# Input load moved into the constants phase, layer-norm statistics split between VectorE and ScalarE by slabs, and reordered start-up in the attention sum

A Trainium2 kernel in raw Bass, reviewed for correctness before it was run.

## The reference

~~~python
import numpy as np
import jax
import jax.numpy as jnp
def _softmax(x, axis=-1):
    return jax.nn.softmax(x, axis=axis)
def _gelu(x):
    return jax.nn.gelu(x, approximate=True)
def _silu(x):
    return jax.nn.silu(x)
def _sigmoid(x):
    return jax.nn.sigmoid(x)
def _layernorm(x, axis=-1, eps=1e-05):
    m = jnp.mean(x, axis=axis, keepdims=True)
    v = jnp.var(x, axis=axis, keepdims=True)
    return (x - m) / jnp.sqrt(v + eps)
def _scatter_add(tgt, idx, src, axis=0):
    return tgt.at[idx].add(src)
def _segment_sum(src, seg, n):
    return jax.ops.segment_sum(src, seg, n)
kernel_name = 'mk_gnn_ffn_d1_gnn_r8_45f413'
def setup_inputs(seed: int=0):
    np.random.seed(seed)
    _w = jnp.asarray
    def _rec_inputs():
        import jax
        import jax.numpy as jnp
        _gk = jax.random.key(seed)
        x = -8.776e-05 + 1 * jax.random.normal(jax.random.fold_in(_gk, 1), (6250, 256), jnp.float32)
        src = jax.random.randint(jax.random.fold_in(_gk, 2), (200000,), 0, 6250, jnp.int32)
        dst = jnp.minimum((6250 * jax.random.uniform(jax.random.fold_in(_gk, 3), (200000,)) ** 2.0).astype(jnp.int32), 49999)
        _o = jnp.argsort(dst, stable=True)
        src = src[_o]
        dst = dst[_o]
        return (x, src, dst)
    x, src, dst = _rec_inputs()
    def _L0_gnn_setup():
        import jax, jax.numpy as jnp
        import numpy as np
        N = 2500
        E = 40000
        HID = 256
        HEADS = 8
        HD = HID // HEADS
        key = jax.random.key(seed)
        ks = jax.random.split(key, 12)
        scale = 1.0 / np.sqrt(HID).astype(np.float32)
        def lin_w(k):
            return jax.random.normal(k, (HID, HID), jnp.float32) * scale
        def lin_b(k):
            return jax.random.normal(k, (HID,), jnp.float32) * 0.01
        return {'h': jax.random.normal(ks[0], (N, HID), jnp.float32), 'Wq': lin_w(ks[1]), 'bq': lin_b(ks[2]), 'Wk': lin_w(ks[3]), 'bk': lin_b(ks[4]), 'Wv': lin_w(ks[5]), 'bv': lin_b(ks[6]), 'Wo': lin_w(ks[7]), 'bo': lin_b(ks[8]), 'rows': jax.random.randint(ks[9], (E,), 0, N), 'cols': jax.random.randint(ks[10], (E,), 0, N)}
    _L0_gnn_all = _L0_gnn_setup()
    _L0_gnn_in = {k: v for k, v in _L0_gnn_all.items() if k in ('Wq', 'bq', 'Wk', 'bk', 'Wv', 'bv', 'Wo', 'bo')}
    del _L0_gnn_all
    def _L0_ffn_setup():
        import jax, jax.numpy as jnp
        import numpy as np
        B, N, D = (16, 512, 256)
        NUM_EXPERTS, TOP_K, HEADS = (4, 2, 4)
        N_EDGES = 131072
        LN_EPS = 1e-05
        def _layernorm(x, g, b):
            mu = x.mean(-1, keepdims=True)
            var = ((x - mu) ** 2).mean(-1, keepdims=True)
            return (x - mu) * jax.lax.rsqrt(var + LN_EPS) * g + b
        def _forward(x, edge_index, W_gat, att_src, att_dst, b_gat, ln_gamma, ln_beta, W1, b1, W2, b2):
            Bc, Nc, Dc = x.shape
            M = Bc * Nc
            x_flat = x.reshape(M, Dc)
            h = (x_flat @ W_gat).reshape(M, HEADS, NUM_EXPERTS)
            loops = jnp.arange(M, dtype=edge_index.dtype)
            src = jnp.concatenate([edge_index[0], loops])
            dst = jnp.concatenate([edge_index[1], loops])
            a_src = (h * att_src).sum(-1)
            a_dst = (h * att_dst).sum(-1)
            e = jax.nn.leaky_relu(a_src[src] + a_dst[dst], negative_slope=0.2)
            e_max = jax.ops.segment_max(e, dst, num_segments=M)
            ee = jnp.exp(e - e_max[dst])
            denom = jax.ops.segment_sum(ee, dst, num_segments=M)
            alpha = ee / (denom[dst] + 1e-16)
            msg = h[src] * alpha[:, :, None]
            agg = jax.ops.segment_sum(msg, dst, num_segments=M).reshape(M, HEADS * NUM_EXPERTS) + b_gat
            scores = _layernorm(agg, ln_gamma, ln_beta).reshape(M, HEADS, NUM_EXPERTS).mean(1)
            scores = scores.reshape(Bc, Nc, NUM_EXPERTS)
            topk_s, topk_i = jax.lax.top_k(scores, TOP_K)
            w = jax.nn.softmax(topk_s, axis=-1)
            out = jnp.zeros_like(x)
            for ei in range(NUM_EXPERTS):
                g = jnp.where(topk_i == ei, w, 0.0).sum(-1)
                hh = jax.nn.gelu(x @ W1[ei] + b1[ei], approximate=False)
                out = out + g[..., None] * (hh @ W2[ei] + b2[ei])
            return out
        key = jax.random.key(seed)
        ks = jax.random.split(key, 8)
        s = 0.05
        return {'x': jax.random.normal(ks[0], (B, N, D), jnp.float32), 'W_gat': jax.random.normal(ks[1], (D, HEADS * NUM_EXPERTS), jnp.float32) * s, 'att_src': jax.random.normal(ks[2], (HEADS, NUM_EXPERTS), jnp.float32) * s, 'att_dst': jax.random.normal(ks[3], (HEADS, NUM_EXPERTS), jnp.float32) * s, 'b_gat': jnp.zeros((HEADS * NUM_EXPERTS,), jnp.float32), 'ln_gamma': jnp.ones((HEADS * NUM_EXPERTS,), jnp.float32), 'ln_beta': jnp.zeros((HEADS * NUM_EXPERTS,), jnp.float32), 'W1': jax.random.normal(ks[4], (NUM_EXPERTS, D, 2 * D), jnp.float32) * s, 'b1': jnp.zeros((NUM_EXPERTS, 2 * D), jnp.float32), 'W2': jax.random.normal(ks[5], (NUM_EXPERTS, 2 * D, D), jnp.float32) * s, 'b2': jnp.zeros((NUM_EXPERTS, D), jnp.float32), 'edge_index': jax.random.randint(ks[6], (2, N_EDGES), 0, B * N, jnp.int32)}
    _L0_ffn_all = _L0_ffn_setup()
    _L0_ffn_in = {k: v for k, v in _L0_ffn_all.items() if k in ('W_gat', 'att_src', 'att_dst', 'b_gat', 'ln_gamma', 'ln_beta', 'W1', 'b1', 'W2', 'b2', 'edge_index')}
    del _L0_ffn_all
    return {'x': x, 'src': src, 'dst': dst, 'L0_gnn_Wq': _L0_gnn_in['Wq'], 'L0_gnn_bq': _L0_gnn_in['bq'], 'L0_gnn_Wk': _L0_gnn_in['Wk'], 'L0_gnn_bk': _L0_gnn_in['bk'], 'L0_gnn_Wv': _L0_gnn_in['Wv'], 'L0_gnn_bv': _L0_gnn_in['bv'], 'L0_gnn_Wo': _L0_gnn_in['Wo'], 'L0_gnn_bo': _L0_gnn_in['bo'], 'L0_ffn_W_gat': _L0_ffn_in['W_gat'], 'L0_ffn_att_src': _L0_ffn_in['att_src'], 'L0_ffn_att_dst': _L0_ffn_in['att_dst'], 'L0_ffn_b_gat': _L0_ffn_in['b_gat'], 'L0_ffn_ln_gamma': _L0_ffn_in['ln_gamma'], 'L0_ffn_ln_beta': _L0_ffn_in['ln_beta'], 'L0_ffn_W1': _L0_ffn_in['W1'], 'L0_ffn_b1': _L0_ffn_in['b1'], 'L0_ffn_W2': _L0_ffn_in['W2'], 'L0_ffn_b2': _L0_ffn_in['b2'], 'L0_ffn_edge_index': _L0_ffn_in['edge_index']}
def reference(x, src, dst, L0_gnn_Wq, L0_gnn_bq, L0_gnn_Wk, L0_gnn_bk, L0_gnn_Wv, L0_gnn_bv, L0_gnn_Wo, L0_gnn_bo, L0_ffn_W_gat, L0_ffn_att_src, L0_ffn_att_dst, L0_ffn_b_gat, L0_ffn_ln_gamma, L0_ffn_ln_beta, L0_ffn_W1, L0_ffn_b1, L0_ffn_W2, L0_ffn_b2, L0_ffn_edge_index):
    import jax
    import jax.numpy as jnp
    def _L0_gnn_ref(h, Wq, bq, Wk, bk, Wv, bv, Wo, bo, rows, cols):
        import jax, jax.numpy as jnp
        import numpy as np
        N = 2500
        E = 40000
        HID = 256
        HEADS = 8
        HD = HID // HEADS
        n = h.shape[0]
        scaling = HD ** (-0.5)
        q = (h @ Wq + bq).reshape(n, HD, HEADS) * scaling
        k = (h @ Wk + bk).reshape(n, HD, HEADS)
        v = (h @ Wv + bv).reshape(n, HD, HEADS)
        s = jnp.einsum('edh,edh->eh', q[rows], k[cols])
        m = jax.ops.segment_max(s, rows, num_segments=n)
        e = jnp.exp(s - m[rows])
        z = jax.ops.segment_sum(e, rows, num_segments=n)
        attn = e / z[rows]
        out = jax.ops.segment_sum(attn[:, None, :] * v[cols], rows, num_segments=n)
        return out.reshape(n, -1) @ Wo + bo
    def _L0_ffn_ref(x, W_gat, att_src, att_dst, b_gat, ln_gamma, ln_beta, W1, b1, W2, b2, edge_index):
        import jax, jax.numpy as jnp
        import numpy as np
        B, N, D = (16, 512, 256)
        NUM_EXPERTS, TOP_K, HEADS = (4, 2, 4)
        N_EDGES = 131072
        LN_EPS = 1e-05
        def _layernorm(x, g, b):
            mu = x.mean(-1, keepdims=True)
            var = ((x - mu) ** 2).mean(-1, keepdims=True)
            return (x - mu) * jax.lax.rsqrt(var + LN_EPS) * g + b
        def _forward(x, edge_index, W_gat, att_src, att_dst, b_gat, ln_gamma, ln_beta, W1, b1, W2, b2):
            Bc, Nc, Dc = x.shape
            M = Bc * Nc
            x_flat = x.reshape(M, Dc)
            h = (x_flat @ W_gat).reshape(M, HEADS, NUM_EXPERTS)
            loops = jnp.arange(M, dtype=edge_index.dtype)
            src = jnp.concatenate([edge_index[0], loops])
            dst = jnp.concatenate([edge_index[1], loops])
            a_src = (h * att_src).sum(-1)
            a_dst = (h * att_dst).sum(-1)
            e = jax.nn.leaky_relu(a_src[src] + a_dst[dst], negative_slope=0.2)
            e_max = jax.ops.segment_max(e, dst, num_segments=M)
            ee = jnp.exp(e - e_max[dst])
            denom = jax.ops.segment_sum(ee, dst, num_segments=M)
            alpha = ee / (denom[dst] + 1e-16)
            msg = h[src] * alpha[:, :, None]
            agg = jax.ops.segment_sum(msg, dst, num_segments=M).reshape(M, HEADS * NUM_EXPERTS) + b_gat
            scores = _layernorm(agg, ln_gamma, ln_beta).reshape(M, HEADS, NUM_EXPERTS).mean(1)
            scores = scores.reshape(Bc, Nc, NUM_EXPERTS)
            topk_s, topk_i = jax.lax.top_k(scores, TOP_K)
            w = jax.nn.softmax(topk_s, axis=-1)
            out = jnp.zeros_like(x)
            for ei in range(NUM_EXPERTS):
                g = jnp.where(topk_i == ei, w, 0.0).sum(-1)
                hh = jax.nn.gelu(x @ W1[ei] + b1[ei], approximate=False)
                out = out + g[..., None] * (hh @ W2[ei] + b2[ei])
            return out
        return _forward(x, edge_index, W_gat, att_src, att_dst, b_gat, ln_gamma, ln_beta, W1, b1, W2, b2)
    x = x + _L0_gnn_ref(_layernorm(x, axis=-1), L0_gnn_Wq, L0_gnn_bq, L0_gnn_Wk, L0_gnn_bk, L0_gnn_Wv, L0_gnn_bv, L0_gnn_Wo, L0_gnn_bo, src, dst)
    x = x + _L0_ffn_ref(_layernorm(x, axis=-1)[None], L0_ffn_W_gat, L0_ffn_att_src, L0_ffn_att_dst, L0_ffn_b_gat, L0_ffn_ln_gamma, L0_ffn_ln_beta, L0_ffn_W1, L0_ffn_b1, L0_ffn_W2, L0_ffn_b2, L0_ffn_edge_index)[0]
    return x
_drawn_inputs = setup_inputs
def setup_inputs(seed=0):
    import zlib
    import numpy as np
    out = dict(_drawn_inputs(seed))
    spreads = {'L0_ffn_b_gat': (0.0, 0.1),
     'L0_ffn_ln_gamma': (1.0, 0.2),
     'L0_ffn_ln_beta': (0.0, 0.1),
     'L0_ffn_b1': (0.0, 0.1),
     'L0_ffn_b2': (0.0, 0.1)}
    factors = {'L0_gnn_bq': 5.684, 'L0_gnn_bk': 8.0}
    for name, (base, spread) in spreads.items():
        noise = np.random.default_rng([zlib.crc32(name.encode()), seed]).standard_normal(out[name].shape)
        drawn = base * np.exp(spread * noise) if base else spread * noise
        out[name] = jnp.asarray(drawn.astype(out[name].dtype))
    for name, factor in factors.items():
        out[name] = (out[name] * factor).astype(out[name].dtype)
    return out
~~~

## The kernel before

This version passed the check below.

Parts that the change does not touch are left out, as marked.

~~~python
from contextlib import ExitStack
import concourse.bass as bass
from concourse import mybir
F32 = mybir.dt.float32
BF16 = mybir.dt.bfloat16
I32 = mybir.dt.int32
ALU = mybir.AluOpType
ACT = mybir.ActivationFunctionType
AX = mybir.AxisListType
PE, DVE = mybir.EngineType.PE, mybir.EngineType.DVE
P = 128
N = 6250
D = 256
NB = 50
NPAD = NB * P
FULL = N // P
REST = N - FULL * P
EPS = 1e-5
LOWEST = -1.0e38
HEADS = 8
HD = D // HEADS
GH = 4
EX = 4
GROW = GH * EX + GH
FF = 512
U = 10
BLOCKS = 49
KEYS_HI = 64
FAR = float(1 << 20)
PAD_KEY = KEYS_HI * P - 1
SHIFT = 8
STEP = (1 << SHIFT) // P
HALF = 8
# ... lines 34 to 41 left out
ATT = Edges("att", 200000, 1568, 13, 128)
GAT = Edges("gat", 131072 + BLOCKS * P, 1088, 12, 100)
H = 8
TH = H * STEP
assert TH * HEADS == P and ATT.items % (2 * H) == 0
GI = 12
GT = GI * STEP
assert GAT.items == 2 * GI * (NB // 2)
class Region:
    def __init__(self, nc, tag):
        self.nc, self.tag, self.ctx, self.sems = nc, tag, ExitStack(), []
    def __enter__(self):
        return self
    def __exit__(self, *e):
        if self.sems and e[0] is None:
            self.nc.clear_and_free_semaphores(self.sems)
            self.nc.all_engine_barrier()
        return self.ctx.__exit__(*e)
    def sb(self, name, shape, dt=F32):
        return self.ctx.enter_context(self.nc.sbuf_tensor(f"{self.tag}_{name}", shape, dt))
    def ps(self, name, shape, dt=F32):
        return self.ctx.enter_context(self.nc.psum_tensor(f"{self.tag}_{name}", shape, dt))
    def sem(self, name):
        self.sems.append(self.nc.alloc_semaphore(f"{self.tag}_{name}"))
        return self.sems[-1]
class Chain:
    def __init__(self, eng, sem, n=0):
        self.eng, self.sem, self.n = eng, sem, n
    def inc(self, instruction):
        instruction.then_inc(self.sem, 1)
        self.n += 1
    def wait(self):
        self.eng.wait_ge(self.sem, self.n)
def item_blocks(nc, engine, item_block, n, count):
    return nc.values_load_multi_w_load_instructions(item_block[:, bass.ds(n, count)], engines=(engine,), min_val=0, max_val=BLOCKS - 1)[1]
def quad_one_hots(v, hot, iota4, keys, tiles):
    shape = [P, tiles // 4, iota4.shape[1], 4]
    return v.tensor_tensor(hot, iota4.unsqueeze(1).to_broadcast(shape), keys.rearrange("p (q j) -> p q j", j=4).unsqueeze(2).to_broadcast(shape), ALU.is_equal)
def bc(ap, shape):
    return ap.to_broadcast(shape)
def constants(nc, c):
    with Region(nc, "const") as r:
        made = r.sem("const_made")
        iota_i = r.sb("iota_i", [P, P], I32)
        col_i = r.sb("col_i", [P, 1], I32)
        with nc.Block() as block:
            @block.gpsimd
            def _(e):
                e.memset(c["ident"][:], 0.0).then_inc(made, 1)
                e.iota(iota_i[:], pattern=[[1, P]], base=0, channel_multiplier=0).then_inc(made, 1)
                e.iota(col_i[:], pattern=[[1, 1]], base=0, channel_multiplier=1).then_inc(made, 1)
                e.wait_ge(made, 3)
                e.affine_select(out=c["ident"][:], in_=c["ident"][:], compare_op=ALU.not_equal, fill=1.0,
                                base=0, pattern=[[-1, P]], channel_multiplier=1).then_inc(made, 1)
                e.tensor_copy(c["iota"][:], iota_i[:]).then_inc(made, 1)
                e.tensor_copy(c["col"][:], col_i[:]).then_inc(made, 1)
                e.wait_ge(made, 6)
def normalise(nc, tag, x_sb, xc, rstd, load=None):
    with Region(nc, tag) as r:
        mean = r.sb("mean", [P, NB])
        sq = r.sb("sq", [P, NB // 5, D])
        x_loaded, stat, squared, root = r.sem("x_loaded"), r.sem("stat"), r.sem("squared"), r.sem("root")
        with nc.Block() as block:
            @block.sync
            def _(e):
                if load is not None:
                    e.wait_ge(stat, 1)
                    e.dma_start(x_sb[:, 0:FULL, :], load[0:FULL * P, :].rearrange("(b p) d -> p b d", p=P)).then_inc(x_loaded, 16)
                    e.dma_start(x_sb[0:REST, FULL, :], load[FULL * P:N, :]).then_inc(x_loaded, 16)
                    e.wait_ge(x_loaded, 32)
            @block.vector
            def _(v):
                ch = Chain(v, stat)
                if load is not None:
                    ch.inc(v.memset(x_sb[:, FULL:NB, :], 0.0))
                    v.wait_ge(x_loaded, 32)
                ch.inc(v.tensor_reduce(mean[:], x_sb[:], AX.X, ALU.add))
                ch.wait()
                ch.inc(v.tensor_scalar(mean[:], mean[:], 1.0 / D, None, ALU.mult))
                ch.wait()
                ch.inc(v.tensor_tensor(xc[:], x_sb[:], bc(mean[:].unsqueeze(2), [P, NB, D]), ALU.subtract))
                ch.wait()
                for b in range(0, NB, NB // 5):
                    half = slice(b, b + NB // 5)
                    ch.inc(v.tensor_tensor(sq[:], xc[:, half, :], xc[:, half, :], ALU.mult))
                    ch.wait()
                    ch.inc(v.tensor_reduce(rstd[:, half], sq[:], AX.X, ALU.add))
                    ch.wait()
                v.tensor_scalar(rstd[:], rstd[:], 1.0 / D, EPS, ALU.mult, ALU.add).then_inc(squared, 1)
                v.wait_ge(root, 1)
                ch.inc(v.reciprocal(rstd[:], rstd[:]))
                ch.wait()
            @block.scalar
            def _(a):
                a.wait_ge(squared, 1)
                a.activation(rstd[:], rstd[:], ACT.Sqrt).then_inc(root, 1)
def project(nc, c, xc, rstd, w, q_sb, kv):
    with Region(nc, "proj") as r:
        W = r.sb("W", [P, 2, 3 * D])
        brow = r.sb("brow", [P, 3 * D])
        stage = r.sb("stage", [P, 2, D])
        xT = r.sb("xT", [P, 2, D])
        rows = r.sb("rows", [P, 2, 2 * D])
        psT = [r.ps(f"psT{i}", [P, D]) for i in range(2)]
        psqk = [r.ps(f"psqk{i}", [P, 2 * D]) for i in range(2)]
        psv = [r.ps(f"psv{i}", [P, D]) for i in range(2)]
        w_loaded, w_ready = r.sem("w_loaded"), r.sem("w_ready")
        staged, turned, xT_ready = r.sem("staged"), r.sem("turned"), r.sem("xT_ready")
        multiplied, biased = r.sem("multiplied"), r.sem("biased")
        stored, rows_free = r.sem("stored"), r.sem("rows_free")
        with nc.Block() as block:
            @block.sync
            def _(s):
                for i, n in enumerate("qkv"):
                    s.dma_start(W[:, :, i * D:(i + 1) * D], w["W" + n].rearrange("(c p) n -> p c n", p=P)).then_inc(w_loaded, 16)
                    s.dma_start(brow[:, i * D:(i + 1) * D], w["b" + n].partition_broadcast(P)).then_inc(w_loaded, 16)
                s.sem_inc(rows_free, 2)
                with s.Fori(0, NB // U) as it:
                    for k in range(U):
                        n = it * U + k
                        s.wait_ge(biased, n + 3)
                        for i in range(2):
                            s.dma_start(kv[i][bass.ds(n * P, P), :], rows[:, k % 2, i * D:(i + 1) * D]).then_inc(stored, 16)
                        s.wait_ge(stored, n * 32 + 32)
                        s.sem_inc(rows_free, 1)
            @block.scalar
            def _(a):
                def put_stage(n, k):
                    a.wait_ge(turned, n + 1)
                    a.activation(stage[:, k % 2, :], xc[:, n, :], ACT.Copy, scale=rstd[:, bass.ds(n, 1)]).then_inc(staged, 1)
                a.sem_inc(xT_ready, 2)
                with a.Fori(0, NB // U) as it:
# ... lines 174 to 205 left out
            def _(v):
                v.wait_ge(w_loaded, 96)
                v.tensor_scalar(W[:, :, 0:D], W[:, :, 0:D], HD ** -0.5, None, ALU.mult)
                v.tensor_scalar(brow[:, 0:D], brow[:, 0:D], HD ** -0.5, None, ALU.mult).then_inc(w_ready, 1)
                v.wait_ge(w_ready, 1)
                v.sem_inc(biased, 2)
# ... lines 212 to 219 left out
def sort_edges(nc, c, g, key_tile, idx_tile, key_flat, sorted_rows, first):
    with Region(nc, g.name + "_sort") as r:
# ... lines 222 to 257 left out
        with nc.Block() as block:
# ... lines 259 to 268 left out
            def _(e):
# ... lines 270 to 272 left out
                e.memset(blank[:].rearrange("p (j f) -> p j f", f=4)[:, :, 2:3], -1.0).then_inc(filled, 1)
                e.memset(tri[:], 1.0).then_inc(made, 1)
                e.memset(triT[:], 1.0).then_inc(made, 1)
                e.memset(pay[0][:], 0.0).then_inc(made, 1)
                e.memset(pay[1][:], 0.0).then_inc(made, 1)
                e.memset(zero[:], 0.0).then_inc(made, 1)
                e.wait_ge(made, 5)
                e.affine_select(out=tri[:], in_=tri[:], compare_op=ALU.is_gt, fill=0.0, base=0,
                                pattern=[[-1, P]], channel_multiplier=1).then_inc(made, 1)
                e.affine_select(out=triT[:], in_=triT[:], compare_op=ALU.is_gt, fill=0.0, base=0,
                                pattern=[[1, P]], channel_multiplier=-1).then_inc(made, 1)
                e.wait_ge(made, 7)
            @block.vector
            def _(v):
# ... lines 287 to 296 left out
                v.wait_ge(split, 2)
                v.tensor_tensor(hi_f[:], key[:], lo[:, 0:g.tiles], ALU.subtract).then_inc(split, 1)
                v.wait_ge(split, 3)
                v.tensor_scalar(hi[:, 0:g.tiles], hi_f[:], 1.0 / P, None, ALU.mult).then_inc(split, 1)
                v.wait_ge(split, 4)
                with v.Fori(0, g.tiles // (2 * HALF)) as it:
# ... lines 303 to 308 left out
            def _(t):
                t.sem_inc(counted, 2)
                t.wait_ge(made, 7)
                t.matmul(ps_count[:], zero[:], tri[:], start=True, stop=True, skip_group_check=True)
                with t.Fori(0, g.tiles // (2 * HALF)) as it:
# ... lines 314 to 320 left out
        with Region(nc, g.name + "_sort") as r2, nc.Block() as block:
            done, based = r2.sem("start_done"), r2.sem("based")
            @block.vector
            def _(v):
                ch = Chain(v, done)
                ch.inc(v.tensor_copy(prefix[:], ps_count[:]))
                ch.wait()
                ch.inc(v.memset(start[:], 0.0))
                ch.wait()
                ch.inc(v.tensor_tensor_scan(prefix[:], prefix[:], start[:], 0.0, ALU.add, ALU.add))
                ch.wait()
                ch.inc(v.tensor_scalar(total[:, 0:1], prefix[:, P - 1:P], float(STEP * P - 1), None, ALU.add))
                ch.wait()
                ch.inc(v.tensor_copy(whole[:], total[:, 0:1]))
                ch.wait()
                ch.inc(v.tensor_scalar(whole[:], whole[:], SHIFT, SHIFT, ALU.logical_shift_right, ALU.logical_shift_left))
                ch.wait()
                ch.inc(v.tensor_copy(total[:, 2:3], whole[:]))
                ch.inc(v.tensor_scalar(total[:, 3:4], c["col"][0:KEYS_HI, :], float(BLOCKS), FAR, ALU.is_ge, ALU.mult))
# ... lines 340 to 351 left out
        with Region(nc, g.name + "_rank") as r3, nc.Block() as block:
# ... lines 353 to 358 left out
            LOOPS = g.tiles // (2 * HALF)
# ... lines 360 to 461 left out
def unpack(nc, c, g, sorted_rows, first, key_line, lo_line, idx, lo, item_block):
    C, T = g.chunks, g.chunk
# ... lines 464 to 533 left out
def attention_scores(nc, c, g, idx, lo_line, item_block, q_sb, k_rows, scores):
    LOOPS = g.items // (2 * H)
    with Region(nc, "score") as r:
# ... lines 537 to 550 left out
        with nc.Block() as block:
# ... lines 552 to 628 left out
            def _(v):
                def compare(h, m):
                    v.wait_ge(row_loaded[h], (m - h) * 8 + 16)
                    v.tensor_scalar(hot[h][:], hot[h][:], c["col"][:, 0:1], None, ALU.is_equal).then_inc(hot_ready, 1)
                def reduce(n, k):
                    v.wait_ge(multiplied, n + 1 + H)
                    i = k % H
                    v.tensor_reduce(s_tile[k // H][:, i * STEP:(i + 1) * STEP, :], prod[k % 2][:].rearrange("p (t d h) -> p t h d", t=STEP, h=HEADS),
                                    AX.X, ALU.add).then_inc(reduced, 1)
                def body(it, last=False):
                    for k in range(2 * H):
# ... lines 640 to 642 left out
                        if k > 1:
                            v.wait_ge(reduced, n - 1)
                        v.tensor_tensor(prod[k % 2][:], k_got[i][:], ps_q[k % 2][:], ALU.mult).then_inc(multiplied, 1)
                        if k:
                            if i == 1:
# ... lines 648 to 658 left out
def segment_softmax(nc, c, g, heads, scores, key_line, probs):
    R, W = g.chunk, g.chunks * P
    with Region(nc, g.name + "_softmax") as r:
# ... lines 662 to 673 left out
        with nc.Block() as block:
# ... lines 675 to 701 left out
            def _(v):
# ... lines 703 to 708 left out
                ch.inc(v.tensor_tensor(cut[:], key[:, 0:W + 1], key[:, 1:W + 2], ALU.is_equal))
                ch.wait()
                ch.inc(v.tensor_scalar(cut[:], cut[:], -1.0, -LOWEST, ALU.add, ALU.mult))
                ch.wait()
                for i in range(2):
                    fwd = i == 0
# ... lines 715 to 717 left out
                    for h in range(heads):
                        src = s[:, h, :] if fwd else f[:, h, :]
                        ch.inc(v.tensor_tensor_scan(run(back[:]), edge, run(src), LOWEST, ALU.add, ALU.max))
                        ch.wait()
                        ch.inc(v.tensor_copy(ends[0:R, 0, h:h + 1], back[:, W - 1:W] if fwd else back[:, 0:1]))
                        ch.wait()
                    ch.inc(v.tensor_reduce(carry[:, 0:1], edge, AX.X, ALU.min))
                    ch.wait()
                    v.tensor_copy(ends[0:R, 1, 0:heads], carry[:, 0:1].to_broadcast([R, heads])).then_inc(sent, 1)
                    v.wait_ge(turned, 2 * i + 1)
                    ch.inc(v.tensor_copy(back[0:heads, 0:R], ps_ends[0:heads, 1, 0:R]))
                    ch.inc(v.memset(over[:], LOWEST))
                    ch.wait()
                    to = over[0:heads, 1:R + 1] if fwd else over[0:heads, 0:R][:, ::-1]
                    v.tensor_tensor_scan(to, run(back[0:heads, 0:R]), run(ps_ends[0:heads, 0, 0:R]), LOWEST, ALU.add, ALU.max).then_inc(sent, 1)
                    v.wait_ge(turned, 2 * i + 2)
                    ch.inc(v.tensor_copy(carry[:], ps_carry[0:R, 0:heads]))
                    ch.wait()
                    for h in range(heads):
                        src = s[:, h, :] if fwd else f[:, h, :]
                        ch.inc(v.tensor_tensor_scan(run(f[:, h, :]), edge, run(src), carry[:, h:h + 1], ALU.add, ALU.max))
                    ch.wait()
                for h in range(heads):
                    v.tensor_tensor(f[:, h, :], s[:, h, :], f[:, h, :], ALU.subtract).then_inc(ready, 1)
def attention_sum(nc, c, g, idx, lo, item_block, v_rows, probs, acc):
    LOOPS = g.items // (2 * H)
    A = D + HEADS
    RING = 4
    with Region(nc, "sum") as r:
# ... lines 747 to 759 left out
        with nc.Block() as block:
# ... lines 761 to 768 left out
            def _(a):
# ... lines 770 to 774 left out
                def body(it, last=False):
                    for k in range(2 * H):
                        n, h, i, m = it * 2 * H + k, k // H, k % H, it * 2 + k // H
                        if i == 1 and not (last and h):
                            a.wait_ge(weighted, (m + 1) * H)
                            put_p(1 - h, m + 1)
                        if i == 1 and not (last and h):
# ... lines 782 to 793 left out
            def _(e):
                with e.Fori(0, LOOPS) as it:
                    for k in range(2 * H):
                        n, h, i = it * 2 * H + k, k // H, k % H
                        if i == 0:
                            e.wait_ge(slotted, it * 2 + h + 1)
                        e.wait_ge(weighted, n + 1)
                        e.sem_inc(issued, 1)
                        for j in range(STEP):
                            e.indirect_dma_start(out=v_got[i][:, j * D:(j + 1) * D], out_offset=None, in_=v_rows,
                                                 in_offset=bass.IndirectOffsetOnAxis(ap=slot[h][:, i * STEP + j:i * STEP + j + 1], axis=0)).then_inc(got[i], 16)
            @block.tensor
            def _(t):
                def turn(h, m):
                    t.wait_ge(p_loaded[h], (m - h) * 8 + 16)
                    t.wait_ge(tiled, m + 1)
                    t.transpose(ps_p[h][:].rearrange("p t h -> p (t h)"), p_line[h][:], c["ident"][:]).then_inc(turned, 1)
                def body(it, last=False):
                    for k in range(2 * H):
                        n = it * 2 * H + k
                        t.wait_ge(weighted, n + 1 + H)
                        t.wait_ge(beside, n + 1)
                        t.wait_ge(added, n + 1)
                        for j in range(STEP):
                            i = t.matmul(ps_a[k % RING][:], hot[k % RING][:, j, :], w[k % RING][:, j, :], start=j == 0, stop=j == STEP - 1)
                        i.then_inc(summed, 1)
                        if k % H == 0 and not (last and k):
                            turn(1 - k // H, it * 2 + k // H + 1)
                t.sem_inc(summed, RING)
                t.sem_inc(turned, 2)
                turn(0, 0)
                with t.Fori(0, LOOPS - 1) as it:
                    body(it)
                body(LOOPS - 1, True)
            @block.vector
            def _(v):
                def add(n, k):
                    b = v.value_load(item_block[:, bass.ds(n, 1)], min_val=0, max_val=BLOCKS - 1)
                    v.wait_ge(summed, n + 1 + RING)
                    v.wait_ge(added, n + RING)
                    v.tensor_tensor(acc[:, b, :], acc[:, b, :], ps_a[k % RING][:], ALU.add).then_inc(added, 1)
                v.memset(acc[:], 0.0).then_inc(added, 1)
                v.wait_ge(added, 1)
                v.sem_inc(added, RING - 1)
                v.sem_inc(weighted, H)
                with v.Fori(0, LOOPS) as it:
                    for k in range(2 * H):
                        n, m, i = it * 2 * H + k, it * 2 + k // H, k % H
                        v.wait_ge(summed, n + 1)
                        v.tensor_tensor(hot[k % RING][:], c["iota"][:].unsqueeze(1).to_broadcast([P, STEP, P]),
                                        lo[:, bass.ds(n * STEP, STEP)].unsqueeze(2).to_broadcast([P, STEP, P]), ALU.is_equal)
                        v.wait_ge(got[i], m * 16 * STEP + 16 * STEP)
                        if i == 0:
                            v.wait_ge(tiled, m + 3)
                        v.tensor_tensor(w[k % RING][:, :, 0:D].rearrange("p t (d h) -> p t d h", h=HEADS), v_got[i][:].rearrange("p (t d h) -> p t d h", t=STEP, h=HEADS),
                                        p_tile[k // H][:, i * STEP:(i + 1) * STEP, :].unsqueeze(2).to_broadcast([P, STEP, HD, HEADS]), ALU.mult).then_inc(weighted, 1)
                        if k:
                            add(n - 1, k - 1)
                    add(n, k)
                v.wait_ge(added, g.items + RING)
def attention_out(nc, c, acc, w_out, b_out, x_sb):
    A = D + HEADS
    AHEAD = 4
    with Region(nc, "out") as r:
        W = r.sb("W", [P, 2, D])
        brow = r.sb("brow", [P, D])
        inv = r.sb("inv", [P, NB, HEADS])
        stage = r.sb("stage", [P, AHEAD + 1, D])
        yT = r.sb("yT", [P, 2, D])
        psT = [r.ps(f"psT{i}", [P, D]) for i in range(2)]
        ps_y = [r.ps(f"ps_y{i}", [P, D]) for i in range(2)]
        loaded, inverse, staged, turned = r.sem("loaded"), r.sem("inverse"), r.sem("staged"), r.sem("turned")
        yT_ready, multiplied, added = r.sem("yT_ready"), r.sem("multiplied"), r.sem("added")
        with nc.Block() as block:
            @block.sync
# ... lines 869 to 873 left out
            def _(v):
                ch = Chain(v, inverse)
                ch.inc(v.tensor_scalar(inv[:], acc[:, :, D:A], 1e-30, None, ALU.max))
                ch.wait()
                ch.inc(v.reciprocal(inv[:], inv[:]))
                v.wait_ge(loaded, 32)
                ch.inc(v.tensor_tensor(x_sb[:], x_sb[:], brow[:].unsqueeze(1).to_broadcast([P, NB, D]), ALU.add))
                ch.wait()
                v.sem_inc(added, 2)
                def put_stage(n, k):
                    v.wait_ge(turned, n + 2 - AHEAD if k >= AHEAD else it * U + 2)
                    v.tensor_tensor(stage[:, k % (AHEAD + 1), :].rearrange("p (d h) -> p d h", h=HEADS), acc[:, n, 0:D].rearrange("p (d h) -> p d h", h=HEADS),
                                    inv[:, n, :].unsqueeze(1).to_broadcast([P, HD, HEADS]), ALU.mult).then_inc(staged, 1)
                with v.Fori(0, NB // U) as it:
                    for k in range(AHEAD):
                        put_stage(it * U + k, k)
                    for k in range(U):
# ... lines 891 to 893 left out
                        v.wait_ge(multiplied, n + 3)
                        v.tensor_tensor(x_sb[:, n, :], x_sb[:, n, :], ps_y[k % 2][:], ALU.add).then_inc(added, 1)
            @block.tensor
            def _(t):
# ... lines 898 to 925 left out
def gat_rows(nc, c, xc, rstd, w_gat, att_src, att_dst, xT_all, table, a_dst):
    F = GH * EX
    with Region(nc, "gat_rows") as r:
        W = r.sb("W", [P, 2, F])
# ... lines 930 to 938 left out
        with nc.Block() as block:
# ... lines 940 to 948 left out
            def _(a):
                def put_stage(n, k):
                    a.wait_ge(turned, n + 1)
                    a.activation(stage[:, k % 2, :], xc[:, n, :], ACT.Copy, scale=rstd[:, bass.ds(n, 1)]).then_inc(staged, 1)
                a.sem_inc(xT_ready, 2)
                with a.Fori(0, NB // U) as it:
# ... lines 955 to 985 left out
            def _(v):
# ... lines 987 to 996 left out
                for i in range(2):
                    v.tensor_tensor(prod[:, i], rows[:, :, 0:F], att[:, i, :].unsqueeze(1).to_broadcast([P, NB, F]), ALU.mult).then_inc(scored, 1)
                v.wait_ge(scored, 2)
                for i, to in enumerate((rows[:, :, F:GROW], a_dst[:])):
                    v.tensor_reduce(to, prod[:, i].rearrange("p b (h e) -> p b h e", e=EX), AX.X, ALU.add).then_inc(scored, 1)
                v.wait_ge(scored, 4)
def gat_scores_and_experts(nc, c, g, idx, lo_line, item_block, table, a_dst, kept_rows, scores, xT_all, w1, b1, w2, b2, y):
    F = GH * EX
    FC = FF // P
    L = GT * GH
    LOOPS = g.items // (2 * GI)
    with Region(nc, "gat_score") as r:
# ... lines 1009 to 1030 left out
        with nc.Block() as block:
            @block.sync
            def _(s):
# ... lines 1034 to 1038 left out
                for free in (rows_free, line_free, y_free):
                    s.sem_inc(free, 2)
                def load(h, m):
                    s.dma_start(hot[h][:], lo_line[bass.ds(m * GT * P, GT * P)].partition_broadcast(P)).then_inc(row_loaded[h], 16)
                def body(it, last=False):
# ... lines 1044 to 1167 left out
def gat_sum(nc, c, g, lo, item_block, kept_rows, probs, acc):
    F = GH * EX
    LOOPS = g.items // (2 * GI)
    ROOM = 64
    PARTS = 3
    L = GT * GH
    with Region(nc, "gat_sum") as r:
# ... lines 1175 to 1190 left out
        with nc.Block() as block:
# ... lines 1192 to 1201 left out
            def _(e):
                e.memset(zero[:], 0.0).then_inc(blank, 1)
                with e.Fori(0, LOOPS) as it:
                    for h in range(2):
# ... lines 1206 to 1208 left out
                        e.sem_inc(passed, 1)
                        e.tensor_tensor(part[h][:, :, 2, :], left[h][:], part[h][:, :, 1, :], ALU.subtract).then_inc(parted, 1)
            @block.tensor
            def _(t):
# ... lines 1213 to 1218 left out
                def turn(h, m):
                    t.wait_ge(p_loaded[h], (m - h) * 8 + 16)
                    t.wait_ge(weighted, m + 2)
                    t.wait_ge(beside, m + 2)
                    t.transpose(ps_p[:].rearrange("p t h -> p (t h)"), p_line[h][:], c["ident"][0:L, 0:L]).then_inc(turned, 1)
# ... lines 1224 to 1240 left out
            def _(a):
                a.sem_inc(beside, 2)
                with a.Fori(0, LOOPS) as it:
                    for h in range(2):
# ... lines 1245 to 1247 left out
                        a.activation(w[h][:, :, F:GROW], ps_p[:], ACT.Copy).then_inc(beside, 1)
                        a.wait_ge(weighted, m + 3)
                        a.wait_ge(beside, m + 3)
                        a.activation(part[h][:, :, 0, :], w[h][:], ACT.Copy).then_inc(halved, 1)
# ... lines 1252 to 1254 left out
            def _(v):
# ... lines 1256 to 1259 left out
                with v.Fori(0, LOOPS) as it:
                    for h in range(2):
# ... lines 1262 to 1265 left out
                        v.tensor_tensor(w[h][:, :, 0:F].rearrange("p t (h e) -> p t h e", e=EX), rows[h][:, :, 0:F].rearrange("p t (h e) -> p t h e", e=EX),
                                        ps_p[:].unsqueeze(3).to_broadcast([P, GT, GH, EX]), ALU.mult).then_inc(weighted, 1)
                        quad_one_hots(v, hot[h][:], iota4[:], lo_b[:, bass.ds(m * GT, GT)], GT)
                        v.wait_ge(halved, m * 2 + 1)
                        v.tensor_tensor(left[h][:], w[h][:], part[h][:, :, 0, :], ALU.subtract).then_inc(lessened, 1)
                v.wait_ge(summed, 2 * LOOPS + 2)
                v.tensor_copy(acc[:], ps_acc[:, 0:NB, 2 * GROW:3 * GROW]).then_inc(taken, 1)
# ... lines 1273 to 1276 left out
def route(nc, c, acc, b_gat, gamma, beta, gate):
    F = GH * EX
    with Region(nc, "route") as r:
# ... lines 1280 to 1291 left out
        with nc.Block() as block:
# ... lines 1293 to 1304 left out
            def _(a):
                a.wait_ge(vary, 1)
                a.activation(var[:], var[:], ACT.Sqrt).then_inc(root, 1)
                a.wait_ge(shifted, 1)
                a.activation(gate[:], gate[:], ACT.Exp).then_inc(raised, 1)
            @block.vector
            def _(v):
                ch = Chain(v, done)
                def step(i):
                    ch.inc(i)
                    ch.wait()
                def rows(ap):
                    return ap.unsqueeze(1).to_broadcast([P, NB, F])
# ... lines 1318 to 1329 left out
                step(v.tensor_reduce(var[:], y2[:], AX.X, ALU.add))
                v.tensor_scalar(var[:], var[:], 1.0 / F, EPS, ALU.mult, ALU.add).then_inc(vary, 1)
                v.wait_ge(root, 1)
                step(v.reciprocal(var[:], var[:]))
                step(v.tensor_tensor(y[:], y[:], each(var[:], F), ALU.mult))
# ... lines 1335 to 1338 left out
                step(v.tensor_reduce(top[:], sc[:], AX.X, ALU.max))
                v.tensor_tensor(gate[:], sc[:], each(top[:], EX), ALU.subtract).then_inc(shifted, 1)
                other = sc[:].unsqueeze(2).to_broadcast([P, NB, EX, EX])
                own = sc[:].unsqueeze(3).to_broadcast([P, NB, EX, EX])
# ... lines 1343 to 1353 left out
                step(v.tensor_tensor(gate[:], gate[:], each(top[:], EX), ALU.mult))
def combine(nc, gate, y, x_sb, out):
    with Region(nc, "combine") as r:
        y_in = [r.sb(f"y_in{k}", [P, EX, D]) for k in range(U)]
        y_loaded = [r.sem(f"y_loaded{k}") for k in range(U)]
        used, added, stored = r.sem("used"), r.sem("added"), r.sem("stored")
        with nc.Block() as block:
# ... lines 1361 to 1368 left out
            def _(a):
                def store(n):
                    a.wait_ge(used, n + 1 + U)
                    a.dma_start(out[bass.ds(n * P, P), :], x_sb[:, n, :]).then_inc(stored, 16)
                with a.Fori(0, FULL // U) as it:
                    for k in range(U):
                        store(it * U + k)
                for n in range(FULL // U * U, FULL):
                    store(n)
                a.wait_ge(used, FULL + 1 + U)
                a.dma_start(out[FULL * P:N, :], x_sb[0:REST, FULL, :]).then_inc(stored, 16)
                a.wait_ge(stored, 16 * (FULL + 1))
            @block.vector
            def _(v):
                v.sem_inc(used, U)
                with v.Fori(0, NB // U) as it:
                    for k in range(U):
                        n = it * U + k
                        v.wait_ge(y_loaded[k], it * 16 + 16)
                        for e in range(EX):
                            if e:
                                v.wait_ge(added, n * (EX - 1) + e)
                            i = v.scalar_tensor_tensor(out=x_sb[:, n, :], in0=y_in[k][:, e, :], scalar=gate[:, n, e:e + 1],
                                                       in1=x_sb[:, n, :], op0=ALU.mult, op1=ALU.add)
                            i.then_inc(added if e + 1 < EX else used, 1)
def program(nc, x, att_key_tile, att_idx_tile, att_key_flat, Wq, bq, Wk, bk, Wv, bv, Wo, bo,
            gat_key_tile, gat_idx_tile, gat_key_flat, W_gat, att_src, att_dst, b_gat, ln_gamma, ln_beta, W1, b1, W2, b2, out):
    def dram(name, shape, dt=F32):
        return nc.dram_tensor(name, shape, dt).ap()
    def ordered(r, g, key_tile, idx_tile, key_flat):
        n = g.name
        idx, lo = r.sb(n + "_idx", [P, g.slots], I32), r.sb(n + "_lo", [P, g.slots])
        block, first = r.sb(n + "_block", [1, g.items], I32), r.sb(n + "_first", [KEYS_HI, 1])
        rows, key_line, lo_line = dram(n + "_rows", (g.pos, 4)), dram(n + "_key_line", (g.pos,)), dram(n + "_lo_line", (g.pos,))
        sort_edges(nc, c, g, key_tile, idx_tile, key_flat, rows, first)
        unpack(nc, c, g, rows, first, key_line, lo_line, idx, lo, block)
        return idx, lo, block, key_line, lo_line
    with Region(nc, "top") as top:
        c = {"ident": top.sb("ident", [P, P]), "iota": top.sb("iota", [P, P]), "col": top.sb("col", [P, 1])}
        constants(nc, c)
        x_sb = top.sb("x_sb", [P, NB, D])
        with Region(nc, "att") as r0:
            idx, lo, block, key_line, lo_line = ordered(r0, ATT, att_key_tile, att_idx_tile, att_key_flat)
            scores, probs = dram("att_scores", (ATT.slots, HEADS, P)), dram("att_probs", (ATT.slots, HEADS, P))
            k_rows, v_rows = dram("k_rows", (NPAD, D)), dram("v_rows", (NPAD, D))
            with Region(nc, "q") as r:
                q_sb = r.sb("q_sb", [P, NB, D])
                with Region(nc, "centred") as r2:
                    xc, rstd = r2.sb("xc", [P, NB, D]), r2.sb("rstd", [P, NB])
                    normalise(nc, "norm0", x_sb, xc, rstd, x)
                    project(nc, c, xc, rstd, {"Wq": Wq, "bq": bq, "Wk": Wk, "bk": bk, "Wv": Wv, "bv": bv}, q_sb, (k_rows, v_rows))
                attention_scores(nc, c, ATT, idx, lo_line, block, q_sb, k_rows, scores)
            segment_softmax(nc, c, ATT, HEADS, scores, key_line, probs)
            with Region(nc, "sums") as r:
                acc = r.sb("acc", [P, NB, D + HEADS])
                attention_sum(nc, c, ATT, idx, lo, block, v_rows, probs, acc)
                attention_out(nc, c, acc, Wo, bo, x_sb)
        with Region(nc, "gat") as r:
            idx, lo, block, key_line, lo_line = ordered(r, GAT, gat_key_tile, gat_idx_tile, gat_key_flat)
            scores, probs = dram("gat_scores", (GAT.slots, GH, P)), dram("gat_probs", (GAT.slots, GH, P))
            table, kept_rows = dram("gat_table", (NPAD, GROW)), dram("gat_kept", (GAT.items // GI * P, GT * GROW))
            xT_all = r.sb("xT_all", [P, 2, NPAD])
            a_dst, gate = r.sb("a_dst", [P, NB, GH]), r.sb("gate", [P, NB, EX])
            acc = r.sb("acc", [P, NB, GROW])
            with Region(nc, "centred2") as r2:
                xc, rstd = r2.sb("xc", [P, NB, D]), r2.sb("rstd", [P, NB])
                normalise(nc, "norm1", x_sb, xc, rstd)
                gat_rows(nc, c, xc, rstd, W_gat, att_src, att_dst, xT_all, table, a_dst)
            y = dram("expert_out", (NPAD, EX * D))
            gat_scores_and_experts(nc, c, GAT, idx, lo_line, block, table, a_dst, kept_rows, scores, xT_all, W1, b1, W2, b2, y)
            segment_softmax(nc, c, GAT, GH, scores, key_line, probs)
            gat_sum(nc, c, GAT, lo, block, kept_rows, probs, acc)
            route(nc, c, acc, b_gat, ln_gamma, ln_beta, gate)
            combine(nc, gate, y, x_sb, out)
def kernel(x, src, dst, L0_gnn_Wq, L0_gnn_bq, L0_gnn_Wk, L0_gnn_bk, L0_gnn_Wv, L0_gnn_bv, L0_gnn_Wo, L0_gnn_bo,
           L0_ffn_W_gat, L0_ffn_att_src, L0_ffn_att_dst, L0_ffn_b_gat, L0_ffn_ln_gamma, L0_ffn_ln_beta,
           L0_ffn_W1, L0_ffn_b1, L0_ffn_W2, L0_ffn_b2, L0_ffn_edge_index):
    import numpy as np
    import concourse.bacc as bacc
    from concourse.bass_utils import run_bass_kernel_spmd
# ... lines 1449 to 1464 left out
    for i, a in enumerate(given):
        a = np.ascontiguousarray(a)
        arrays[f"in_{i}"] = a
        args.append(nc.dram_tensor(f"in_{i}", a.shape, mybir.dt.from_np(a.dtype), kind="ExternalInput").ap())
    out = nc.dram_tensor("out", (N, D), F32, kind="ExternalOutput").ap()
# ... lines 1470 to 1473 left out
~~~

## The change

The change hides the load of x behind the edge sort by issuing its two DMAs in the `constants` block and waiting for them only in the first `normalise`. In `normalise`, the sum of squares moves from VectorE to ScalarE, as a `Square` activation with an accumulator output. VectorE centres x in five slabs, so the two engines overlap; with one activation per block, the scratch tile shrinks to two blocks. In `attention_sum`, the starting credit on `weighted` is given before `acc` is zeroed, so the first gathers run under the memset.

~~~diff
--- before.py
+++ after.py
@@ -78,16 +78,22 @@
     shape = [P, tiles // 4, iota4.shape[1], 4]
     return v.tensor_tensor(hot, iota4.unsqueeze(1).to_broadcast(shape), keys.rearrange("p (q j) -> p q j", j=4).unsqueeze(2).to_broadcast(shape), ALU.is_equal)
 def bc(ap, shape):
     return ap.to_broadcast(shape)
-def constants(nc, c):
+def constants(nc, c, x, x_sb, x_loaded):
     with Region(nc, "const") as r:
-        made = r.sem("const_made")
+        made, padded = r.sem("const_made"), r.sem("padded")
         iota_i = r.sb("iota_i", [P, P], I32)
         col_i = r.sb("col_i", [P, 1], I32)
         with nc.Block() as block:
+            @block.sync
+            def _(s):
+                s.wait_ge(padded, 1)
+                s.dma_start(x_sb[:, 0:FULL, :], x[0:FULL * P, :].rearrange("(b p) d -> p b d", p=P)).then_inc(x_loaded, 16)
+                s.dma_start(x_sb[0:REST, FULL, :], x[FULL * P:N, :]).then_inc(x_loaded, 16)
             @block.gpsimd
             def _(e):
+                e.memset(x_sb[:, FULL:NB, :], 0.0).then_inc(padded, 1)
                 e.memset(c["ident"][:], 0.0).then_inc(made, 1)
                 e.iota(iota_i[:], pattern=[[1, P]], base=0, channel_multiplier=0).then_inc(made, 1)
                 e.iota(col_i[:], pattern=[[1, 1]], base=0, channel_multiplier=1).then_inc(made, 1)
                 e.wait_ge(made, 3)
@@ -95,46 +101,41 @@
                                 base=0, pattern=[[-1, P]], channel_multiplier=1).then_inc(made, 1)
                 e.tensor_copy(c["iota"][:], iota_i[:]).then_inc(made, 1)
                 e.tensor_copy(c["col"][:], col_i[:]).then_inc(made, 1)
                 e.wait_ge(made, 6)
-def normalise(nc, tag, x_sb, xc, rstd, load=None):
+def normalise(nc, tag, x_sb, xc, rstd, x_loaded=None):
+    SLAB = NB // 5
     with Region(nc, tag) as r:
         mean = r.sb("mean", [P, NB])
-        sq = r.sb("sq", [P, NB // 5, D])
-        x_loaded, stat, squared, root = r.sem("x_loaded"), r.sem("stat"), r.sem("squared"), r.sem("root")
+        sq = r.sb("sq", [P, 2, D])
+        stat, centred, squared, spread, root = (r.sem(n) for n in ("stat", "centred", "squared", "spread", "root"))
         with nc.Block() as block:
-            @block.sync
-            def _(e):
-                if load is not None:
-                    e.wait_ge(stat, 1)
-                    e.dma_start(x_sb[:, 0:FULL, :], load[0:FULL * P, :].rearrange("(b p) d -> p b d", p=P)).then_inc(x_loaded, 16)
-                    e.dma_start(x_sb[0:REST, FULL, :], load[FULL * P:N, :]).then_inc(x_loaded, 16)
-                    e.wait_ge(x_loaded, 32)
             @block.vector
             def _(v):
                 ch = Chain(v, stat)
-                if load is not None:
-                    ch.inc(v.memset(x_sb[:, FULL:NB, :], 0.0))
+                if x_loaded is not None:
                     v.wait_ge(x_loaded, 32)
-                ch.inc(v.tensor_reduce(mean[:], x_sb[:], AX.X, ALU.add))
-                ch.wait()
-                ch.inc(v.tensor_scalar(mean[:], mean[:], 1.0 / D, None, ALU.mult))
-                ch.wait()
-                ch.inc(v.tensor_tensor(xc[:], x_sb[:], bc(mean[:].unsqueeze(2), [P, NB, D]), ALU.subtract))
-                ch.wait()
-                for b in range(0, NB, NB // 5):
-                    half = slice(b, b + NB // 5)
-                    ch.inc(v.tensor_tensor(sq[:], xc[:, half, :], xc[:, half, :], ALU.mult))
+                for b in range(0, NB, SLAB):
+                    slab = slice(b, b + SLAB)
+                    ch.inc(v.tensor_reduce(mean[:, slab], x_sb[:, slab, :], AX.X, ALU.add))
                     ch.wait()
-                    ch.inc(v.tensor_reduce(rstd[:, half], sq[:], AX.X, ALU.add))
+                    ch.inc(v.tensor_scalar(mean[:, slab], mean[:, slab], 1.0 / D, None, ALU.mult))
                     ch.wait()
-                v.tensor_scalar(rstd[:], rstd[:], 1.0 / D, EPS, ALU.mult, ALU.add).then_inc(squared, 1)
+                    v.tensor_tensor(xc[:, slab, :], x_sb[:, slab, :], bc(mean[:, slab].unsqueeze(2), [P, SLAB, D]), ALU.subtract).then_inc(centred, 1)
+                v.wait_ge(squared, NB)
+                v.tensor_scalar(rstd[:], rstd[:], 1.0 / D, EPS, ALU.mult, ALU.add).then_inc(spread, 1)
                 v.wait_ge(root, 1)
                 ch.inc(v.reciprocal(rstd[:], rstd[:]))
                 ch.wait()
             @block.scalar
             def _(a):
-                a.wait_ge(squared, 1)
+                for b in range(NB):
+                    if b % SLAB == 0:
+                        a.wait_ge(centred, b // SLAB + 1)
+                    if b >= 2:
+                        a.wait_ge(squared, b - 1)
+                    a.activation(sq[:, b % 2, :], xc[:, b, :], ACT.Square, accum_out=rstd[:, b:b + 1]).then_inc(squared, 1)
+                a.wait_ge(spread, 1)
                 a.activation(rstd[:], rstd[:], ACT.Sqrt).then_inc(root, 1)
 def project(nc, c, xc, rstd, w, q_sb, kv):
     with Region(nc, "proj") as r:
         W = r.sb("W", [P, 2, 3 * D])
@@ -831,12 +832,12 @@
                     b = v.value_load(item_block[:, bass.ds(n, 1)], min_val=0, max_val=BLOCKS - 1)
                     v.wait_ge(summed, n + 1 + RING)
                     v.wait_ge(added, n + RING)
                     v.tensor_tensor(acc[:, b, :], acc[:, b, :], ps_a[k % RING][:], ALU.add).then_inc(added, 1)
+                v.sem_inc(weighted, H)
                 v.memset(acc[:], 0.0).then_inc(added, 1)
                 v.wait_ge(added, 1)
                 v.sem_inc(added, RING - 1)
-                v.sem_inc(weighted, H)
                 with v.Fori(0, LOOPS) as it:
                     for k in range(2 * H):
                         n, m, i = it * 2 * H + k, it * 2 + k // H, k % H
                         v.wait_ge(summed, n + 1)
@@ -1404,19 +1405,19 @@
         unpack(nc, c, g, rows, first, key_line, lo_line, idx, lo, block)
         return idx, lo, block, key_line, lo_line
     with Region(nc, "top") as top:
         c = {"ident": top.sb("ident", [P, P]), "iota": top.sb("iota", [P, P]), "col": top.sb("col", [P, 1])}
-        constants(nc, c)
-        x_sb = top.sb("x_sb", [P, NB, D])
+        x_sb, x_loaded = top.sb("x_sb", [P, NB, D]), top.sem("x_loaded")
+        constants(nc, c, x, x_sb, x_loaded)
         with Region(nc, "att") as r0:
             idx, lo, block, key_line, lo_line = ordered(r0, ATT, att_key_tile, att_idx_tile, att_key_flat)
             scores, probs = dram("att_scores", (ATT.slots, HEADS, P)), dram("att_probs", (ATT.slots, HEADS, P))
             k_rows, v_rows = dram("k_rows", (NPAD, D)), dram("v_rows", (NPAD, D))
             with Region(nc, "q") as r:
                 q_sb = r.sb("q_sb", [P, NB, D])
                 with Region(nc, "centred") as r2:
                     xc, rstd = r2.sb("xc", [P, NB, D]), r2.sb("rstd", [P, NB])
-                    normalise(nc, "norm0", x_sb, xc, rstd, x)
+                    normalise(nc, "norm0", x_sb, xc, rstd, x_loaded)
                     project(nc, c, xc, rstd, {"Wq": Wq, "bq": bq, "Wk": Wk, "bk": bk, "Wv": Wv, "bv": bv}, q_sb, (k_rows, v_rows))
                 attention_scores(nc, c, ATT, idx, lo_line, block, q_sb, k_rows, scores)
             segment_softmax(nc, c, ATT, HEADS, scores, key_line, probs)
             with Region(nc, "sums") as r:
~~~

## The check

The check is the build for the chip, then a run in the instruction-level simulator with its race detector on. The run must end, and the outputs must be finite and agree with the reference within bounds. The ways it can end:

A. it passes
B. a data race: two accesses to the same memory (SBUF, PSUM or DRAM) that nothing orders, a PSUM bank conflict among them
C. a semaphore race: a wait that different increments can meet, or an increment or clear that is not ordered with a wait and can change what the wait sees
D. deadlock or hang: instructions wait on each other for ever, whether the build finds the cycle, the simulator stops, or the run times out
E. NaN or inf turns up in an output or on the way
F. wrong values: finite, but they differ from the reference by more than the check allows
G. a read of memory that was never written or still holds another tile's data, or an access out of bounds
H. the build refuses the kernel: no space, an operand or instruction that the hardware rules do not allow, or a check of the builder such as low-precision accumulation
I. the chip stops the program with an error

## The review, before the run

**x_sb and the early DMA.** GpSimd zeroes `x_sb[:, FULL:NB, :]` and increments `padded`. SP runs `s.wait_ge(padded, 1)` before either DMA. The second DMA writes rows 0..105 of block 48, which lie inside the zeroed part, so that overlap is ordered. Each DMA adds 16 to `x_loaded`, and VectorE runs `v.wait_ge(x_loaded, 32)`, the full total, before its first read. No partial count can pass that wait.

The block now ends with the DMAs in flight, so two things need closing.
- Memory: `x_sb` is allocated from `top` before the `const` temporaries and lives to the end. No sort tile can take its bytes.
- Semaphore: `x_loaded` belongs to `top`. The `const` region clears only its own `made` and `padded`. `top` now clears `x_loaded` at its exit, many barriers after VectorE's wait.

Later users of `x_sb` are `attention_out`, the second `normalise` and `combine`. They come after VectorE's wait, through barriers or VectorE's own increments.

**const semaphores.** `made` still counts 3, then 6. `padded` receives one increment, and SP waits for it before the block ends.

**normalise on VectorE.** `SLAB` is 10, giving five slabs. In each, the reduce and the scale go through `Chain` with `ch.wait()`, so `mean` is settled before the subtraction. The subtraction increments `centred` and is not waited for by VectorE. The next slab touches other columns of `mean` and other blocks of `xc`, so nothing overlaps. `stat` now has only `Chain` increments; the memset that SP once waited on is gone together with that wait.

**normalise on ScalarE.** At b = 0, 10, 20, 30, 40 it waits for `centred` at 1 to 5, which matches the slab holding block b. `sq[:, b % 2, :]` was last written by trip b-2. `a.wait_ge(squared, b - 1)` says that trips 0..b-2 are complete, which is exactly enough: at b=2 it asks for 1, at b=49 for 48. Nobody reads `sq`.

Each trip writes its own column, `accum_out=rstd[:, b:b + 1]`. VectorE waits for `squared` at NB = 50, which is every trip, before it scales `rstd` in place. `spread` then releases Sqrt, and `root` releases the reciprocal. The waits form no cycle: all five `centred` increments precede VectorE's wait on `squared`. All five semaphores are at final, waited values before the clear.

**Accumulator semantics.** This place deserves the least trust. `rstd` is not initialised, so `accum_out` must store the row sum rather than add to the old bytes. The increment must also cover that store. The Trainium skill, "ScalarE activation tables: per-element evaluation and per-set limits", describes the accumulator as an engine register that adds the fp32 results along the free dimension. The output is therefore its value, not a read-modify-write of SBUF. Trips 0 and 1 run without a wait between them, but on one in-order engine and into different columns.

**attention_sum.** `v.sem_inc(weighted, H)` moves ahead of the memset. The visible waits on `weighted` are `e.wait_ge(weighted, n + 1)` for gathers into `v_got`, `(m + 1) * H` on ScalarE before `put_p`, and `n + 1 + H` on TensorE. None protects `acc`. The credit of 8 frees the eight fresh `v_got` slots, and TensorE still needs a ninth, real increment. `acc` is touched only by VectorE, after `v.wait_ge(added, 1)`. All totals are unchanged.

**Space and numerics.** `sq` falls from 10 KiB to 2 KiB per partition. `x_sb` was already live during the sort. In the first `normalise`, padded rows give variance 0 plus EPS, which is finite. Everything stays fp32, and the "ScalarE: Activation LUTs" page of the Trainium skill lists a 1 ULP budget for square. The summation order changes only slightly.

**Rules.** Shapes are [128, 256] in and out with a [128, 1] accumulator. One more semaphore stays allocated throughout, which is a small cost.

Chances: A 89%, B 3%, C 2%, D 1%, E 1%, F 1%, G 1%, H 2%, I 0%.

Forecast: A

## The result

The version passed the check.

## Which parts matter

Each of these was run through the same check:

- the change without its part at lines 136 to 835 (from `a.wait_ge(squared, 1)`) of the kernel before: deadlocked ("DeadlockException: Deadlock detected! / simulate(): machine quiescent with 8 timeline(s) still parked — deadlock: /   core 0 I-1329: parked on SemWait { wait: SyncWait { sync_type: semaphore, id: 103, ant_name: Some("norm0_squared"), wait_mode: sem_ge_imm, wait_value: Some(50), wait_reg: None }, receive_overhead_ns: 7 }")

## Why

**Handover of the row sums in `normalise`.** VectorE runs five slabs, each ending in an increment of `centred`. It then stops at `v.wait_ge(squared, NB)`, and only after that increments `spread`. ScalarE runs 50 `Square` activations, each with `.then_inc(squared, 1)`, and then waits for `spread`. All five `centred` increments come before VectorE's wait, so the 50 increments can all happen and there is no cycle.

The run with the part from line 136 left out decides this pair. There ScalarE keeps its old order: `a.wait_ge(squared, 1)` first, then the Sqrt that increments `root`. VectorE's order is the new one: `v.wait_ge(squared, NB)`, then the increment of `spread`, then the wait for `root`. No instruction increments `squared` any more, so both engines park. The tool names `norm0_squared` with a wait value of 50.

**`rstd` columns.** Trip b writes `accum_out=rstd[:, b:b + 1]` into memory that nothing initialises. VectorE scales all of `rstd` only after `squared` reaches 50. The result also needs each column to hold the sum of its own block. A store that added to old bytes, or an accumulator carried from one activation to the next, would give wrong sums or NaN. The pass speaks against both in the simulator.

**`sq`, used in turn.** Trip b writes half `b % 2`, last written in trip b-2. `a.wait_ge(squared, b - 1)` asks for trips 0 to b-2, which is exactly enough: 1 at b=2 and 48 at b=49. Asking for one less would leave no wait between two writes of one half (not run).

**The early load.** GpSimd zeroes blocks 48 and 49 and increments `padded`; SP runs `s.wait_ge(padded, 1)` before both DMAs. VectorE waits for `x_loaded` at 32, the total of the two. The block may end with the DMAs in flight because `x_sb` and `x_loaded` belong to `top`. Had `x_loaded` been taken from the `const` region, that region's exit would have cleared and freed it with the DMAs possibly in flight (not run). A wait for 16 could be met by parts of both DMAs (not run).

**`attention_sum`.** The credit of 8 on `weighted` now comes before the memset of `acc`. It frees eight unused gather buffers. TensorE asks for `n + 1 + H`, which is 9 on the first item, so it still needs a real product. In the printed lines only VectorE touches `acc`, and it waits for `added` after the memset.

**What the evidence does not settle.** The left-out part reaches line 835, so it seems to take in the new place of `v.sem_inc(weighted, H)`. That run stopped in `norm0`, before `attention_sum`, and says nothing about that move. The early load has no run of its own. Both rest on the pass of the whole version and on reading. No timing is shown, so the gain from overlap is open.

## On a chip

A simulator pass does not show that on a chip the increment on each `Square` activation arrives only after its accumulator column has been stored. The Trainium skill's "VectorE: DVE Perf Modes" page reports stale reads of a ScalarE accumulator output by the next operation when no semaphore stands between them, and that a semaphore removes them; those reads were on the same engine. In this code `v.wait_ge(squared, NB)` stands between the ScalarE write and a VectorE read, a pairing that the page does not report for an accumulator output.

## The review in hindsight

The forecast was right. The deciding step was to count `squared`: 50 increments on ScalarE against `v.wait_ge(squared, NB)`, with all five `centred` increments ahead of that wait. The run with the ScalarE part left out parked on exactly that wait.

One step was weaker than it read. From the skill's description of an accumulator register the review concluded "The output is therefore its value, not a read-modify-write of SBUF". That addresses the old bytes in `rstd`. It does not show that the register starts from zero for each of the 50 activations; a carried value would have made running sums. The passing comparison closed this for the simulator, not the cited page.

The closing of `x_loaded` and `x_sb` by their owner, the `top` region, was sound, and so was the count of 9 for TensorE in `attention_sum`.

## What to carry to other kernels

When a reduction moves to another engine, recount its semaphore on both sides: the new producer must give every increment the consumer's new wait asks for, and the producer must not wait, before the last of the increments that this wait asks for, for anything that the consumer does only after that wait. With the producer left out here, the kernel deadlocked at the wait for 50. When a DMA outlives the block that issued it, check that its destination and its semaphore belong to a scope that outlives it, and that the wait is for the full sum of all DMAs sharing that semaphore that can be in flight together.
